# A change to a kernel

A Trainium2 kernel in raw Bass. Each change is traced through the code before it is run; then its result is given, and at the end why.

## The inputs

From the reference program:

~~~python
kernel_name = 'mk_adj_ffn_d1_adj_r2_925aa3'
_drawn_inputs = setup_inputs
def setup_inputs(seed: int=0):
    np.random.seed(seed)
    _w = jnp.asarray
    def _rec_inputs():
        import jax
        import jax.numpy as jnp
        _gk = jax.random.key(seed)
        x = -0.0003929 + 0.9999 * jax.random.normal(jax.random.fold_in(_gk, 1), (64, 128, 256), jnp.float32)
        _a = jax.random.bernoulli(jax.random.fold_in(_gk, 2), 0.0625, (128, 128))
        _a = jnp.logical_or(_a, jnp.swapaxes(_a, -1, -2))
        _a = jnp.logical_or(_a, jnp.eye(128, dtype=bool))
        _af = _a.astype(jnp.float32)
        _af = _af * jax.random.uniform(jax.random.fold_in(_gk, 3), (128, 128), jnp.float32, 0.05, 1)
        adj = _af
        return (x, adj)
    x, adj = _rec_inputs()
    def _L0_gnn_setup():
        import jax, jax.numpy as jnp
        import numpy as np
        B, N, F_IN, F_OUT = (16, 1024, 256, 256)
        key = jax.random.key(seed)
        k1, k2, k3 = jax.random.split(key, 3)
        x = jax.random.normal(k1, (B, N, F_IN), dtype=jnp.float32)
        adj = jax.random.uniform(k2, (N, N), dtype=jnp.float32)
        bound = np.sqrt(6.0 / F_OUT)
        weight = jax.random.uniform(k3, (F_IN, F_OUT), dtype=jnp.float32, minval=-bound, maxval=bound)
        bias = jnp.zeros((F_OUT,), dtype=jnp.float32)
        return {'x': x, 'adj': adj, 'weight': weight, 'bias': bias}
    _L0_gnn_all = _L0_gnn_setup()
    _L0_gnn_in = {k: v for k, v in _L0_gnn_all.items() if k in ('weight', 'bias')}
    del _L0_gnn_all
    def _L0_ffn_setup():
        import jax, jax.numpy as jnp
        import numpy as np
        D_MODEL = 256
        NUM_EXPERTS = 8
        TOP_K = 2
        FFN_MULT = 2
        HIDDEN = FFN_MULT * D_MODEL
        BATCH, SEQ = (4, 1024)
        key = jax.random.key(seed)
        k_x, k_g, k_bg, k_w1, k_w3, k_w2 = jax.random.split(key, 6)
        sd = 1.0 / np.sqrt(D_MODEL).astype(np.float32)
        sh = 1.0 / np.sqrt(HIDDEN).astype(np.float32)
        return {'x': jax.random.normal(k_x, (BATCH, SEQ, D_MODEL), dtype=jnp.float32), 'Wg': jax.random.normal(k_g, (D_MODEL, NUM_EXPERTS), dtype=jnp.float32) * sd, 'bg': jax.random.normal(k_bg, (NUM_EXPERTS,), dtype=jnp.float32) * 0.01, 'W1': jax.random.normal(k_w1, (NUM_EXPERTS, D_MODEL, HIDDEN), dtype=jnp.float32) * sd, 'W3': jax.random.normal(k_w3, (NUM_EXPERTS, D_MODEL, HIDDEN), dtype=jnp.float32) * sd, 'W2': jax.random.normal(k_w2, (NUM_EXPERTS, HIDDEN, D_MODEL), dtype=jnp.float32) * sh}
    _L0_ffn_all = _L0_ffn_setup()
    _L0_ffn_in = {k: v for k, v in _L0_ffn_all.items() if k in ('Wg', 'bg', 'W1', 'W3', 'W2')}
    del _L0_ffn_all
    return {'x': x, 'adj': adj, 'L0_gnn_weight': _L0_gnn_in['weight'], 'L0_gnn_bias': _L0_gnn_in['bias'], 'L0_ffn_Wg': _L0_ffn_in['Wg'], 'L0_ffn_bg': _L0_ffn_in['bg'], 'L0_ffn_W1': _L0_ffn_in['W1'], 'L0_ffn_W3': _L0_ffn_in['W3'], 'L0_ffn_W2': _L0_ffn_in['W2']}
def setup_inputs(seed=0):
    import zlib
    import numpy as np
    out = dict(_drawn_inputs(seed))
    spreads = {'L0_gnn_bias': (0.0, 0.1)}
    factors = {}
    for name, (base, spread) in spreads.items():
        noise = np.random.default_rng([zlib.crc32(name.encode()), seed]).standard_normal(out[name].shape)
        drawn = base * np.exp(spread * noise) if base else spread * noise
        out[name] = jnp.asarray(drawn.astype(out[name].dtype))
    for name, factor in factors.items():
        out[name] = (out[name] * factor).astype(out[name].dtype)
    return out
~~~

## The kernel

This version passes the check below. Parts that the changes do not touch are left out, as marked.

~~~python
from contextlib import ExitStack
import concourse.bass as bass
from concourse import mybir
ALU = mybir.AluOpType
ACT = mybir.ActivationFunctionType
F32 = mybir.dt.float32
F16 = mybir.dt.float16
BF16 = mybir.dt.bfloat16
I32 = mybir.dt.int32
U32 = mybir.dt.uint32
AX_X = mybir.AxisListType.X
MAX_OVER_PARTITIONS = bass.bass_isa.ReduceOp.max
P = 128
EPS = 1e-5
class Steps:
# ... lines 16 to 22 left out
    def link(self, instruction):
        self.mark(instruction)
        self.wait()
    def restart(self, at):
        self.at, self.done = at, 0
def build(nc, x, adj, gnn_w, gnn_b, wg, bg, w1, w3, w2, out):
    B, N, D = x.shape
    E, _, HID = w1.shape
    T = B * N
    TOP = 2
    assert N == P and D == 2 * P and HID == 4 * P and T % (4 * P) == 0
    KC = D // P
    HC = HID // P
    G = 4
    NG = T // (G * P)
# ... lines 38 to 46 left out
    LEAD = 7
    ROUTED = LEAD - 1
    EARLY = ROUTED * PER_GROUP - (E - 1)
    PER_STEP = 2
    SQUARES, CUTS = 4, 4
    PAIR = 2
    FIRST_CUT = SQUARES
    assert HC * D == PIECE and PAIR * SQUARES == E and PAIR * CUTS == E and FIRST_CUT + CUTS == LEAD + 1
    INTERLEAVED = PER_STEP * (NG - 2 - LEAD)
    assert (NG - LEAD) % 2 == 1 and INTERLEAVED < EARLY and (NT - EARLY) % 2 == 0
    X_SCALE = 2.0 ** 11
    DVE_LINKS = {"cut": 36, "tiles": 36}
    ROUTER = 4
# ... lines 60 to 64 left out
    with ExitStack() as ctx:
        def sb(name, shape, dt):
            return ctx.enter_context(nc.sbuf_tensor(name, shape, dt))
        def sem(name):
            return ctx.enter_context(nc.semaphore(name))
# ... lines 70 to 72 left out
        before = sb("before", [P, P], BF16)
        ones = sb("ones", [P, P], BF16)
# ... lines 75 to 82 left out
        bias_row = sb("bias_row", [1, 3, D], F32)
        bias_cut = sb("bias_cut", [1, 3, D], BF16)
        bias3 = sb("bias3", [3, D], BF16)
        wg_sb = sb("wg_sb", [P, KC, E], F32)
        wg_scaled = sb("wg_scaled", [P, KC, E], F32)
# ... lines 88 to 91 left out
        squares = shared[:, :].bitcast(BF16).rearrange("p (k w) -> p k w", k=PAIR)
# ... lines 93 to 130 left out
        first = sb("first", [P, E + 1], F32)
# ... lines 132 to 138 left out
        tile_expert = sb("tile_expert", [P, NTP], F32)
        tile_tmp = sb("tile_tmp", [P, 4, NTP], F32)
        expert_tmp = sb("expert_tmp", [P, 2, E], F32)
        tile_row = sb("tile_row", [P, NTP], I32)
        tile_weights = sb("tile_weights", [P, NTP], I32)
        pad_at = sb("pad_at", [P, E], I32)
# ... lines 145 to 150 stand in the diff
        y = sb("y", [P, 2, 2, D], F32)
        target = sb("target", [P, 2, 2], U32)
        own = sb("own", [P, 2, 2], F32)
        margin = sb("margin", [P, 2, 2], F32)
        tanh = sb("tanh", [P, 2, 2], F32)
        gate = sb("gate", [P, 2, 2], F32)
        adj_loaded = sem("adj_loaded")
        gnn_loaded = sem("gnn_loaded")
        router_loaded = sem("router_loaded")
        bias_moved = sem("bias_moved")
        x_loaded = [sem(f"x_loaded{i}") for i in range(2)]
        w_loaded = [sem(f"w_loaded{i}") for i in range(SQUARES)]
# ... lines 163 to 170 left out
        dve_passed = sem("dve_passed")
        pool_step = sem("pool_step")
        dve_step = sem("dve_step")
        consts_ready = sem("consts_ready")
        degree_sum = sem("degree_sum")
        degree_root = sem("degree_root")
# ... lines 177 to 182 stand in the diff
        norm1_ready = sem("norm1_ready")
        xn_ready = sem("xn_ready")
        z_ready = sem("z_ready")
        zt_ready = sem("zt_ready")
        gnn_ready = sem("gnn_ready")
        h1_done = sem("h1_done")
# ... lines 189 to 198 left out
        picks_ready = sem("picks_ready")
        before_ready = sem("before_ready")
        places_ready = sem("places_ready")
        squares_act = sem("squares_act")
        squares_dve = sem("squares_dve")
        squares_summed = sem("squares_summed")
# ... lines 205 to 210 stand in the diff
        counts_ready = sem("counts_ready")
        pad_at_ready = sem("pad_at_ready")
        tiles_ready = sem("tiles_ready")
        x_turned = sem("x_turned")
        xt_ready = sem("xt_ready")
        own_ready = sem("own_ready")
# ... lines 217 to 229 left out
        def phase1_steps(engine, step, between, steps=None):
# ... lines 231 to 240 left out
            for n in range(SQUARES):
                step(n, n % 2, "squares")
            step(SQUARES, SQUARES % 2, "scales")
            pairs(FIRST_CUT + 1, LEAD, "cut")
            step(LEAD, LEAD % 2, "cut")
            between()
            step(LEAD + 1, (LEAD + 1) % 2, "tiles")
            step(LEAD + 2, (LEAD + 2) % 2, "tiles")
            pairs(LEAD + 3, NG - 2, "tiles")
            step(NG - 2, (NG - 2) % 2, "tiles")
            step(NG - 1, (NG - 1) % 2, "last")
            step(NG, NG % 2, "end")
        def early(n, par, k):
            return (n - (LEAD + 1)) * PER_STEP + k, ((par - (LEAD + 1)) * PER_STEP + k) % 2
        def tiles_after(engine, tile, after_first, late=lambda: None):
            for i in range(INTERLEAVED, EARLY):
                tile(i, i % 2)
                if i == INTERLEAVED:
                    after_first()
            late()
            with engine.Fori(0, (NT - EARLY) // 2 - 1) as i:
                for k in range(2):
                    tile(i * 2 + (EARLY + k), (EARLY + k) % 2)
            tile(NT - 2, (NT - 2) % 2)
            tile(NT - 1, (NT - 1) % 2)
        def is_first(n, k=1):
            return isinstance(n, int) and n < k
        block = ctx.enter_context(nc.Block())
        @block.sync
        def _(sp):
            sp.dma_start(adj_sb[:, :], adj).then_inc(adj_loaded, 16)
            sp.dma_start(xg[:, 0, :, :], tokens_in[0:G * P, :].rearrange("(t p) d -> p t d", p=P)
                         ).then_inc(x_loaded[0], 16)
            sp.dma_start(gw_sb[:, :, :], gnn_w.rearrange("(c p) d -> p c d", p=P)).then_inc(gnn_loaded, 16)
            sp.dma_start(bias_row[:, 0, :], gnn_b.rearrange("(a d) -> a d", a=1)).then_inc(gnn_loaded, 16)
            sp.dma_start(wg_sb[:, :, :], wg.rearrange("(c p) e -> p c e", p=P)).then_inc(router_loaded, 16)
# ... lines 277 to 291 stand in the diff
                    sp.wait_ge(margin_ready, i - 1)
                at = sp.value_load(tile_row[0:1, bass.ds(i, 1)], min_val=0, max_val=E * REGION)
                sp.dma_start(xr[:, par, :, :],
# ... lines 295 to 302 stand in the diff
                                 h1[:, par, :, :]).then_inc(h1_stored[par], 16)
                    if not (isinstance(n, int) and n + 2 >= NG):
                        sp.dma_start(xg[:, par, :, :], tokens_in[bass.ds((n + 2) * (G * P), G * P), :].rearrange(
                            "(t p) d -> p t d", p=P)).then_inc(x_loaded[par], 16)
                if kind == "tiles":
                    for k in range(PER_STEP):
                        i, tile_par = early(n, par, k)
                        load_tile(i + 2, tile_par)
            def first_tiles():
                sp.wait_ge(tiles_ready, 1)
                for par in range(2):
                    sp.wait_ge(scattered[par], 16 * TOP * G * ((ROUTED + 1 - par) // 2))
                load_tile(0, 0)
                load_tile(1, 1)
            phase1_steps(sp, step, first_tiles)
            for i in range(INTERLEAVED + 2, EARLY):
                load_tile(i, i % 2)
            sp.wait_ge(pad_at_ready, 1)
            for e in range(E):
                at = sp.value_load(pad_at[0:1, e:e + 1], min_val=0, max_val=E * REGION - TILE)
                sp.dma_start(routed[bass.ds(at, TILE), :].rearrange("(c p) w -> p c w", p=P),
                             pad_rows[:, :, :]).then_inc(pads_stored, 16)
            sp.wait_ge(pads_stored, 16 * E)
            sp.wait_ge(blank_stored, 16)
            for par in range(2):
                sp.wait_ge(scattered[par], 16 * TOP * G * NG // 2)
            sp.wait_ge(tiles_ready, 2)
            with sp.Fori(0, (NT - EARLY) // 2) as i:
# ... lines 331 to 333 left out
        def _(pool):
# ... lines 335 to 338 left out
            nc.gpsimd.memset(ones[:, :], 1.0)
# ... lines 340 to 342 left out
            steps.link(nc.gpsimd.memset(pad_rows[:, :, :], 0.0))
# ... lines 344 to 364 left out
            def low_parts(n, par):
                for t in range(G):
                    pool.wait_ge(high_ready, n * G + t + 1)
                    nc.gpsimd.tensor_tensor(rows16[:, par, t, D:2 * D], xn2[:, par, t, :], rows16[:, par, t, 0:D],
                                            ALU.subtract).then_inc(low_ready, 1)
# ... lines 370 to 378 left out
            def add(i, par):
                pool.wait_ge(y_ready, i + 1)
                if not is_first(i):
# ... lines 382 to 387 left out
            def step(n, par, kind):
                if kind == "tiles":
                    low_parts(n - 1, 1 - par)
                    if is_first(n, LEAD + 2):
                        scatter(n - 2, par)
                    else:
                        i, tile_par = early(n, par, 0)
                        add(i - 1, 1 - tile_par)
                    add(*early(n, par, 0))
# ... lines 397 to 402 left out
                if kind == "end":
                    low_parts(n - 1, 1 - par)
                    add(INTERLEAVED - 1, (INTERLEAVED - 1) % 2)
                    scatter(n - 1, 1 - par)
                    return
                if not is_first(n):
                    low_parts(n - 1, 1 - par)
                if not is_first(n, 2):
# ... lines 411 to 416 left out
            tiles_after(pool, add, lambda: None, lambda: stored(NG))
            pool.wait_ge(y_added, NT * 32)
        @block.scalar
        def _(act):
# ... lines 421 to 435 left out
            def tile(i, par, turn_next=True, between=lambda hc: None):
                def high(hc):
                    act.wait_ge(hid_ready, i * HC + hc + 1)
                    nc.scalar.copy(hh[:, par, 0, hc, :], hid[:, hc, :]).then_inc(hid_high, 1)
                if not is_first(i, 2):
                    act.wait_ge(down_ready, i - 1)
                for hc in range(HC):
                    act.wait_ge(up_ready, i * HC + hc + 1)
                    if not (is_first(i) and hc < 2):
                        act.wait_ge(hid_ready, i * HC + hc - 1)
                    nc.scalar.activation(silu[:, hc % 2, :], bank[hc][:, 0:TILE], ACT.Silu,
                                         scale=silu_scale[:, 0:1]).then_inc(silu_ready, 1)
                    if hc >= 1:
                        high(hc - 1)
                    between(hc)
                high(HC - 1)
                if turn_next and not (isinstance(i, int) and i == NT - 1):
# ... lines 453 to 458 stand in the diff
                    act.wait_ge(gnn_ready, n * G + t - 1)
                nc.scalar.copy(zt[:, t % 2, :], bank[t % 2][:, 0:D]).then_inc(zt_ready, 1)
            def take_xn2(n, t):
                act.wait_ge(turned2, n * G + t + 1)
                if not (is_first(n) and t < 2):
                    act.wait_ge(logits_ready, n * G + t - 1)
                nc.scalar.copy(xn2t[:, t % 2, :], bank[t % 2][:, 0:D]).then_inc(xn2t_ready, 1)
            def normalise2(n, par, tiles=range(G)):
                act.wait_ge(norm2_ready, n + 1)
                if not is_first(n, 2):
# ... lines 469 to 473 left out
            def high_parts(n, par, tiles=range(G)):
                if not is_first(n, 2):
# ... lines 476 to 479 left out
            def square_weights(n, pieces):
# ... lines 481 to 483 left out
                for k, j in pieces:
                    at = (n * PAIR + k + 1) * SLOT + j * PIECE
                    nc.scalar.activation(squares[:, k, j * PIECE:(j + 1) * PIECE], weights[:, at:at + PIECE],
# ... lines 487 to 497 left out
            def lead_step(n, par, kind):
# ... lines 499 to 501 left out
                def square(*pieces):
                    if kind == "squares":
# ... lines 504 to 507 left out
                if not is_first(n):
# ... lines 509 to 513 left out
                if not is_first(n):
# ... lines 515 to 519 left out
                if not is_first(n):
# ... lines 521 to 527 left out
                if not is_first(n):
# ... lines 529 to 536 left out
            def step(n, par, kind):
# ... lines 538 to 548 left out
                    take_xn2(n - 1, 3)
                    normalise2(n, par)
                    high_parts(n - 1, 1 - par)
                elif kind == "end":
                    take_xn2(n - 1, 0)
                    take_xn2(n - 1, 1)
# ... lines 555 to 560 stand in the diff
                        if not is_first(n, LEAD + 2):
                            normalise2(n - 1, 1 - par, [hc])
                    take_z(n, 0)
                    take_z(n, 1)
                    if not is_first(n, LEAD + 2):
                        root(n - 1, 1, stats2_ready, std2_ready)
                    take_z(n, 2)
# ... lines 568 to 573 stand in the diff
                    turn_x(*early(n, par, 1))
                    take_xn2(n - 1, 2)
                    take_xn2(n - 1, 3)
                    high_parts(n - 1, 1 - par)
                    tile(*early(n, par, 1), False, lambda hc: normalise1(n + 1, 1 - par, [hc]))
                else:
                    lead_step(n, par, kind)
            phase1_steps(act, step, lambda: None)
            tiles_after(act, tile, lambda: None)
        @block.vector
        def _(dve):
            steps = Steps(dve, dve_step)
            link, mark = steps.link, steps.mark
            dve.wait_ge(adj_loaded, 16)
            link(nc.vector.tensor_reduce(degree[:, 0:1], adj_sb[:, :], AX_X, ALU.add))
            nc.vector.tensor_scalar(degree[:, 1:2], degree[:, 0:1], 2.0 ** -126, None, ALU.max).then_inc(degree_sum, 1)
            mark(nc.vector.tensor_scalar(degree[:, 0:1], degree[:, 0:1], 0.0, None, ALU.is_gt))
            dve.wait_ge(degree_root, 1)
            link(nc.vector.reciprocal(degree[:, 3:4], degree[:, 2:3]))
# ... lines 593 to 606 stand in the diff
            def stats_of(src, which, ready):
                for t in range(G):
                    mark(nc.vector.bn_aggr(mean_var[:, which, t, :], stats[:, which, t, :]))
                steps.wait()
                nc.vector.tensor_scalar(mean_var[:, which, :, 1], mean_var[:, which, :, 1], EPS, None, ALU.add
                                        ).then_inc(ready, 1)
# ... lines 613 to 619 left out
            def inverse(n, which, std_ready, ready, scale):
                dve.wait_ge(std_ready, n + 1)
                link(nc.vector.reciprocal(inv_std[:, which, :], std[:, which, :]))
                if scale != 1.0:
                    link(nc.vector.tensor_scalar(inv_std[:, which, :], inv_std[:, which, :], scale, None, ALU.mult))
                nc.vector.scalar_tensor_tensor(shift[:, which, :], mean_var[:, which, :, 0], -1.0,
                                               inv_std[:, which, :], ALU.mult, ALU.mult).then_inc(ready, 1)
            def residual(n, par, tiles=range(G)):
                if not is_first(n, 2):
# ... lines 629 to 643 left out
            def route(n, par):
                dve.wait_ge(logits_ready, (n + 1) * G)
                nc.vector.tensor_tensor(
                    logits[:, :, :], bank[ROUTER][:, 0:G * E].rearrange("p (t e) -> p t e", t=G),
# ... lines 648 to 663 left out
                if not is_first(n, 2):
# ... lines 665 to 667 left out
                nc.vector.tensor_tensor(rows[:, par, :, MARGIN], top8[:, :, 0], top8[:, :, 1], ALU.subtract)
# ... lines 669 to 671 left out
                link(nc.vector.tensor_reduce(picks_sum[:, :], picks[:, :, :].rearrange("p t e -> p e t"),
                                             AX_X, ALU.add))
                mark(nc.vector.tensor_scalar(token[:, :], token[:, :], G * P, None, ALU.add))
                if not is_first(n):
# ... lines 676 to 678 left out
            def places(n, par):
                dve.wait_ge(before_ready, n + 1)
                link(nc.vector.tensor_tensor(place[:, :, :], bank[ROUTER][:, 0:G * E].rearrange("p (t e) -> p t e", t=G),
                                             region_of[:, :].unsqueeze(1).to_broadcast([P, G, E]), ALU.add))
                for k in range(TOP):
                    mark(nc.vector.tensor_tensor(place_of[:, k, :, :], onehot[:, k, :, :], place[:, :, :], ALU.mult))
                steps.wait()
                link(nc.vector.tensor_reduce(slot_of[:, :, :], place_of[:, :, :, :], AX_X, ALU.add))
                nc.vector.tensor_copy(slot_index[:, par, :, :], slot_of[:, :, :]).then_inc(places_ready, 1)
            def scales():
                one = Steps(dve, scale_step)
                dve.wait_ge(root_ready, 1)
                one.link(nc.vector.tensor_scalar(low2[:, :].bitcast(I32), norm[:, 2:3].bitcast(I32),
                                                 0x7F800000, None, ALU.bitwise_and))
                one.link(nc.vector.tensor_scalar(inv2[:, :].bitcast(I32), low2[:, :].bitcast(I32),
                                                 0x7F800000, None, ALU.bitwise_xor))
                nc.vector.tensor_scalar(w_scale[:, :], inv2[:, :], 2.0 ** 12, None, ALU.mult)
                nc.vector.tensor_scalar(silu_scale[:, :], low2[:, :], 2.0 ** -13 / X_SCALE, None, ALU.mult)
                nc.vector.tensor_scalar(up_scale[:, :], inv2[:, :], 2.0 ** -9 / X_SCALE, None, ALU.mult)
                one.link(nc.vector.tensor_tensor(cube2[:, :], low2[:, :], low2[:, :], ALU.mult))
                one.link(nc.vector.scalar_tensor_tensor(y_scale[:, :], cube2[:, :], 2.0 ** -19, low2[:, :],
                                                        ALU.mult, ALU.mult))
                dve.sem_inc(w_low, 3)
            def low_weights(n, pieces):
                for piece in pieces:
                    e, j = (n - FIRST_CUT) * PAIR + piece // 3, piece % 3
                    dve.wait_ge(w_high, e * 3 + (j + 1))
                    nc.vector.scalar_tensor_tensor(
                        halves[:, bass.ds(e * (2 * SLOT) + (2 * j + 1) * PIECE, PIECE)],
                        weights[:, bass.ds((e + 1) * SLOT + j * PIECE, PIECE)], w_scale[:, 0:1],
                        halves[:, bass.ds(e * (2 * SLOT) + 2 * j * PIECE, PIECE)], ALU.mult, ALU.subtract
                    ).then_inc(w_low, 1)
            table = Steps(dve, table_step)
            def shared_out(c0, c1, number, taken, start):
                n = c1 - c0
                table.link(nc.vector.tensor_tensor(upto[:, :, :], up_to[:, :, :],
                                                   number[:, :].unsqueeze(1).to_broadcast([P, E, E]), ALU.mult))
                table.link(nc.vector.tensor_reduce(ends[:, :], upto[:, :, :], AX_X, ALU.add))
                table.link(nc.vector.tensor_tensor(
# ... lines 718 to 720 left out
                table.link(nc.vector.tensor_tensor(past_coef[:, 0:n, :], past[:, 0:n, :],
                                                   taken[:, :].unsqueeze(1).to_broadcast([P, n, E]), ALU.mult))
                table.link(nc.vector.tensor_reduce(tile_tmp[:, 0, 0:n], past_coef[:, 0:n, :], AX_X, ALU.add))
                table.mark(nc.vector.tensor_tensor(tile_tmp[:, 1, 0:n], tile_no[:, 0:n], tile_tmp[:, 0, 0:n],
                                                   ALU.subtract))
                table.link(nc.vector.tensor_scalar(tile_tmp[:, 2, 0:n], tile_expert[:, c0:c1], float(E),
                                                   float(TILE), ALU.is_lt, ALU.mult))
                table.link(nc.vector.scalar_tensor_tensor(tile_tmp[:, 3, 0:n], tile_tmp[:, 1, 0:n], start,
                                                          tile_tmp[:, 2, 0:n], ALU.add, ALU.mult))
                nc.vector.scalar_tensor_tensor(tile_row[:, c0:c1], tile_expert[:, c0:c1], float(REGION),
                                               tile_tmp[:, 3, 0:n], ALU.mult, ALU.add)
                nc.vector.tensor_scalar(tile_weights[:, c0:c1], tile_expert[:, c0:c1], float(E - 1),
                                        float(2 * SLOT), ALU.min, ALU.mult).then_inc(tiles_ready, 1)
            def counted(times, dst, rounding):
                dve.wait_ge(counts_ready, times)
                table.link(nc.vector.tensor_copy(count[:, :], bank[ROUTER if times == 2 else SUM][:, 0:E]))
                if times == 2:
                    table.link(nc.vector.tensor_tensor(expert_tmp[:, 0, :], count[:, :], region_of[:, :], ALU.add))
                    nc.vector.tensor_copy(pad_at[:, :], expert_tmp[:, 0, :]).then_inc(pad_at_ready, 1)
                table.link(nc.vector.tensor_scalar(count_i[:, 0, :], count[:, :], float(rounding), None, ALU.add))
                table.link(nc.vector.tensor_scalar(count_i[:, 1, :], count_i[:, 0, :], TILE.bit_length() - 1, None,
                                                   ALU.logical_shift_right))
                table.link(nc.vector.tensor_copy(dst[:, :], count_i[:, 1, :]))
            def early_table():
                counted(1, full, 0)
                shared_out(0, EARLY, full, full, 0.0)
                table.mark(nc.vector.memset(first[:, E:E + 1], 0.0))
                table.link(nc.vector.tensor_tensor(expert_tmp[:, 0, :], full[:, :], ends[:, :], ALU.subtract))
                table.link(nc.vector.tensor_scalar(expert_tmp[:, 1, :], expert_tmp[:, 0, :], float(EARLY), 0.0,
                                                   ALU.add, ALU.max))
                table.link(nc.vector.tensor_tensor(first[:, 0:E], expert_tmp[:, 1, :], full[:, :], ALU.min))
            def late_table():
                counted(2, whole, TILE - 1)
                table.mark(nc.vector.tensor_tensor(left[:, :], whole[:, :], first[:, 0:E], ALU.subtract))
                table.link(nc.vector.tensor_tensor(coef[:, :], whole[:, :], first[:, 1:E + 1], ALU.subtract))
                shared_out(EARLY, NT, left, coef, first[:, 0:1])
            def read_meta(i, par):
                dve.wait_ge(rows_loaded[par], (i - par) * 8 + 16)
                if not is_first(i, 2):
                    dve.wait_ge(y_added, (i - 1) * 32)
                nc.vector.tensor_copy(target[:, par, :], xr[:, par, :, TOKEN].bitcast(I32))
                nc.vector.tensor_scalar(own[:, par, :], xr[:, par, :, FIRST], tile_expert[:, bass.ds(i, 1)], 2.0,
                                        ALU.is_equal, ALU.mult).then_inc(own_ready, 1)
# ... lines 764 to 775 stand in the diff
                    nc.vector.scalar_tensor_tensor(hid[:, hc, :], bank[hc][:, TILE:2 * TILE], up_scale[:, 0:1],
                                                   silu[:, hc % 2, :], ALU.mult, ALU.mult).then_inc(hid_ready, 1)
                    if hc >= 1:
                        low(hc - 1)
                low(HC - 1)
                read_meta(i, par)
                if not is_first(i):
                    scale_y(i - 1, 1 - par)
                dve.wait_ge(tanh_ready, i + 1)
                nc.vector.tensor_scalar(gate[:, par, :], tanh[:, par, :], 1.0, y_scale[:, 0:1], ALU.add, ALU.mult
                                        ).then_inc(gate_ready, 1)
            def scale_y(i, par):
                dve.wait_ge(gate_ready, i + 1)
                dve.wait_ge(down_ready, i + 1)
                for c in range(2):
                    last = nc.vector.tensor_scalar(y[:, par, c, :], bank[DOWN[par]][:, c * D:(c + 1) * D],
                                                   gate[:, par, c:c + 1], None, ALU.mult)
# ... lines 793 to 799 stand in the diff
                        low_weights(n, pieces)
                def square(k):
                    if kind != "squares":
                        return
                    dve.wait_ge(w_loaded[n], 48 * PAIR)
                    if n >= 1:
                        dve.wait_ge(squares_summed, n)
                    piece = weights[:, (n * PAIR + k + 2) * SLOT - PIECE:(n * PAIR + k + 2) * SLOT]
                    nc.vector.tensor_tensor(squares[:, k, SLOT - PIECE:SLOT], piece, piece, ALU.mult
                                            ).then_inc(squares_dve, 1)
                statistics1(n + 1, 1 - par)
                if not is_first(n, 2):
# ... lines 812 to 814 left out
                if not is_first(n, 2):
                    places(n - 2, par)
# ... lines 817 to 819 left out
                if kind == "scales":
                    dve.wait_ge(squares_summed, SQUARES)
                    nc.vector.tensor_reduce(norm[:, 0:1], bank[SUM][:, :], AX_X, ALU.max).then_inc(sum_taken, 1)
                    dve.wait_ge(sum_taken, 1)
                    nc.vector.tensor_scalar(norm[:, 1:2], norm[:, 0:1], 1.05, 2.0 ** -60, ALU.mult, ALU.max
                                            ).then_inc(norm_ready, 1)
                residual(n, par, range(2, G))
                inverse(n, 1, std2_ready, norm2_ready, X_SCALE)
# ... lines 828 to 832 left out
            def step(n, par, kind):
                if kind == "last":
                    inverse(n - 1, 1, std2_ready, norm2_ready, X_SCALE)
                    residual(n, par)
                    inverse(n, 1, std2_ready, norm2_ready, X_SCALE)
                    route(n - 1, 1 - par)
                    places(n - 1, 1 - par)
                elif kind == "end":
                    route(n - 1, 1 - par)
                elif kind == "tiles":
                    residual(n, par, range(0, 2))
                    if not is_first(n, LEAD + 2):
                        inverse(n - 1, 1, std2_ready, norm2_ready, X_SCALE)
                    statistics1(n + 1, 1 - par)
                    if is_first(n, LEAD + 2):
                        places(n - 2, par)
                    residual(n, par, range(2, G))
# ... lines 850 to 867 stand in the diff
            pe.wait_ge(consts_ready, 1)
# ... lines 869 to 875 stand in the diff
                    mm = nc.tensor.matmul(bank[t % 2][:, c * P:(c + 1) * P], xn[:, par, t, c * P:(c + 1) * P],
                                          adj_t[:, :], start=True, stop=True)
                mm.then_inc(z_ready, 1)
            def gnn(n, t):
# ... lines 880 to 885 stand in the diff
                    mm = nc.tensor.matmul(o, zt[:, t % 2, c * P:(c + 1) * P], gw_sb[:, c, :],
                                          start=False, stop=(c == KC - 1))
                mm.then_inc(gnn_ready, 1)
            def turn2(n, par, t):
                pe.wait_ge(xn2_ready, n * G + t + 1)
                for c in range(KC):
                    mm = nc.tensor.transpose(bank[t % 2][:, c * P:(c + 1) * P],
                                             xn2[:, par, t, c * P:(c + 1) * P], ident32[:, :])
# ... lines 894 to 899 stand in the diff
                    mm = nc.tensor.matmul(bank[ROUTER][:, t * E:(t + 1) * E], xn2t[:, t % 2, c * P:(c + 1) * P],
                                          wg_scaled[:, c, :], start=(c == 0), stop=(c == KC - 1))
                mm.then_inc(logits_ready, 1)
            def picks_before(n, par):
                pe.wait_ge(picks_ready, n + 1)
                o = bank[ROUTER]
                nc.tensor.matmul(o[:, 0:G * E], before[:, :], picks[:, :, :].rearrange("p t e -> p (t e)"),
                                 start=True, stop=False)
                for t in range(G - 1):
                    nc.tensor.matmul(o[:, (t + 1) * E:G * E], ones[:, :],
                                     picks[:, t, :].unsqueeze(1).to_broadcast([P, G - 1 - t, E]),
                                     start=False, stop=False)
                nc.tensor.matmul(o[:, 0:G * E], ones[:, :], running[:, par, :].unsqueeze(1).to_broadcast([P, G, E]),
                                 start=False, stop=True).then_inc(before_ready, 1)
            def sum_squares(n):
                for k in range(PAIR):
                    pe.wait_ge(squares_act, (n * PAIR + k + 1) * 2)
                    pe.wait_ge(squares_dve, n * PAIR + k + 1)
                    for j in range(SLOT // 512):
                        mm = nc.tensor.matmul(bank[SUM][:, :], ones[:, :], squares[:, k, j * 512:(j + 1) * 512],
                                              start=(n == 0 and k == 0 and j == 0),
                                              stop=(n == SQUARES - 1 and k == PAIR - 1 and j == SLOT // 512 - 1))
                mm.then_inc(squares_summed, 1)
            def counts(groups, in_bank):
                pe.wait_ge(running_ready, groups)
                pe.wait_ge(places_ready, groups)
                nc.tensor.matmul(bank[in_bank][:, 0:E], ones[:, :], running[:, groups % 2, :], start=True, stop=True
                                 ).then_inc(counts_ready, 1)
            def turn_x(i, par):
                pe.wait_ge(rows_loaded[par], (i - par) * 8 + 16)
                if not is_first(i):
# ... lines 931 to 940 left out
            def down(i, par):
                w = pe.value_load(tile_weights[0:1, bass.ds(i, 1)], min_val=0, max_val=(E - 1) * 2 * SLOT)
                pe.wait_ge(hid_low, (i + 1) * HC)
                if not is_first(i, 2):
                    pe.wait_ge(y_ready, i - 1)
                for c in range(2):
                    terms = [(hc, a, b) for hc in range(HC) for a, b in ((0, 0), (0, 1), (1, 0))]
                    for j, (hc, a, b) in enumerate(terms):
                        mm = nc.tensor.matmul(bank[DOWN[par]][:, c * D:(c + 1) * D],
                                              hh[:, par, a, hc, c * P:(c + 1) * P],
# ... lines 951 to 962 stand in the diff
                        terms = [(k, a, b) for k in range(KC) for a, b in ((0, 0), (0, 1), (1, 0))]
                        for j, (k, a, b) in enumerate(terms):
                            mm = nc.tensor.matmul(
                                bank[hc][:, side * TILE:(side + 1) * TILE],
                                halves[:, bass.ds(w + ((2 * side + a) * PIECE + k * HID + hc * P), P)],
                                xt[:, par, b, k, :], start=(j == 0), stop=(j == len(terms) - 1))
                    mm.then_inc(up_ready, 1)
                if turn_next and not (isinstance(i, int) and i == NT - 1):
                    turn_x(i + 1, 1 - par)
                if not is_first(i):
                    down(i - 1, 1 - par)
# ... lines 974 to 991 left out
            def step(n, par, kind):
                if kind == "end":
                    finish(n - 1, 1 - par, lambda: turn_x(INTERLEAVED, INTERLEAVED % 2))
                elif kind == "last":
                    gnn_products(n, par, lambda t: banks_free(INTERLEAVED - 1) if t == 0 else None)
                    finish(n - 1, 1 - par)
                    picks_before(n - 1, 1 - par)
                elif kind == "tiles":
                    def before_gnn(t):
                        if t == 0 and not is_first(n, LEAD + 2):
                            banks_free(early(n, par, 0)[0] - 1)
                        if t == 2 and is_first(n, LEAD + 2):
                            picks_before(n - 2, par)
                        if t == 3:
                            turn_x(*early(n, par, 0))
                    gnn_products(n, par, before_gnn)
                    if is_first(n, LEAD + 2):
                        pe.wait_ge(tiles_ready, 1)
                        pe.wait_ge(w_low, 3 * E + 3)
                    i, tile_par = early(n, par, 0)
                    tile(i, tile_par, False, (n + 1) * G)
# ... lines 1013 to 1020 stand in the diff
                        if t != 2:
                            return
                        if not is_first(n, 2):
                            picks_before(n - 2, par)
                        if kind == "scales":
                            sum_squares(n - 1)
                    gnn_products(n, par, before_gnn)
                    if kind == "squares" and n >= 1:
# ... lines 1029 to 1039 stand in the diff
def kernel(**inputs):
    import numpy as _np
    import concourse.bacc as _bacc
    from concourse import mybir as _mybir
    from concourse.bass_utils import run_bass_kernel_spmd as _run
    nc = _bacc.Bacc("TRN2", target_bir_lowering=False, num_devices=1)
# ... lines 1046 to 1055 left out
~~~

## The check

Each version is built for the chip and then run in the instruction-level simulator with its race detector on. The run must end, and the outputs must be finite and agree with the reference within bounds. A version can fail by a data race, a semaphore race, a deadlock, NaN or inf, wrong values, a read of memory that it has not written, or a refusal by the build. The simulator fills memory that was never written with NaN and refuses most reads of bytes that still belong to an earlier tile.

## Change 1, to the kernel above

~~~diff
--- before.py
+++ after.py
@@ -145,6 +145,7 @@
         xr = sb("xr", [P, 2, 2, ROW], F32)
         xr16 = xr[:, :, :, :].bitcast(F16)
         xt = sb("xt", [P, 2, 2, KC, TILE], F16)
+        silu_of_one = sb("silu_of_one", [P, 1], F32)
         silu = sb("silu", [P, 2, TILE], F32)
         hid = shared[:, 0:HC * TILE].rearrange("p (c s) -> p c s", c=HC)
         hh = shared[:, HC * TILE:].bitcast(F16).rearrange("p (i a c s) -> p i a c s", i=2, a=2, c=HC)
@@ -177,6 +178,7 @@
         adj_half = sem("adj_half")
         adj_turned = sem("adj_turned")
         bias_cut_ready = sem("bias_cut_ready")
+        wg_ready = sem("wg_ready")
         setup_ready = sem("setup_ready")
         stats1_ready = sem("stats1_ready")
         std1_ready = sem("std1_ready")
@@ -205,6 +207,7 @@
         norm_ready = sem("norm_ready")
         root_ready = sem("root_ready")
         running_ready = sem("running_ready")
+        silu_loaded = sem("silu_loaded")
         scales_ready = sem("scales_ready")
         w_high = sem("w_high")
         w_low = sem("w_low")
@@ -277,15 +280,16 @@
             sp.dma_start(bg_sb[:, :], bg.partition_broadcast(P)).then_inc(router_loaded, 16)
             sp.dma_start(xg[:, 1, :, :], tokens_in[G * P:2 * G * P, :].rearrange("(t p) d -> p t d", p=P)
                          ).then_inc(x_loaded[1], 16)
-            sp.wait_ge(bias_cut_ready, 1)
-            for j in range(3):
-                sp.dma_start(bias3[j:j + 1, :], bias_cut[:, j, :]).then_inc(bias_moved, 16)
             def load_weights(n):
                 for e in range(n * PAIR, (n + 1) * PAIR):
                     for j, (w, c) in enumerate(((w1, KC), (w3, KC), (w2, HC))):
                         at = (e + 1) * SLOT + j * PIECE
                         sp.dma_start(weights[:, at:at + PIECE].rearrange("p (c h) -> p c h", c=c),
                                      w[e].rearrange("(c p) h -> p c h", p=P)).then_inc(w_loaded[n], 16)
+            load_weights(0)
+            sp.wait_ge(bias_cut_ready, 1)
+            for j in range(3):
+                sp.dma_start(bias3[j:j + 1, :], bias_cut[:, j, :]).then_inc(bias_moved, 16)
             def load_tile(i, par):
                 if not is_first(i, 2):
                     sp.wait_ge(x_turned, i - 1)
@@ -295,8 +299,8 @@
                              routed[bass.ds(at, TILE), :].rearrange("(c p) w -> p c w", p=P)
                              ).then_inc(rows_loaded[par], 16)
             def step(n, par, kind):
-                if kind == "squares":
-                    load_weights(n)
+                if kind == "squares" and n + 1 < SQUARES:
+                    load_weights(n + 1)
                 if kind != "end":
                     sp.wait_ge(h1_done, (n + 1) * G)
                     sp.dma_start(out[bass.ds(n * (G * P), G * P), :].rearrange("(t p) d -> p t d", p=P),
@@ -453,6 +457,10 @@
                     turn_x(i + 1, 1 - par)
                 act.wait_ge(margin_ready, i + 1)
                 nc.scalar.activation(tanh[:, par, :], margin[:, par, :], ACT.Tanh, scale=0.5).then_inc(tanh_ready, 1)
+            def load_silu(n, first=False):
+                if not first:
+                    act.wait_ge(silu_loaded, n - LEAD - 1)
+                nc.scalar.activation(silu_of_one[:, :], ones[:, 0:1], ACT.Silu).then_inc(silu_loaded, 1)
             def take_z(n, t):
                 act.wait_ge(z_ready, n * G + t + 1)
                 if not (is_first(n) and t < 2):
@@ -555,6 +563,7 @@
                     turn_x(INTERLEAVED, INTERLEAVED % 2)
                     take_xn2(n - 1, 2)
                     take_xn2(n - 1, 3)
+                    load_silu(n)
                     high_parts(n - 1, 1 - par)
                 elif kind == "tiles":
                     def fill(hc):
@@ -568,6 +577,7 @@
                     take_z(n, 3)
                     root(n + 1, 0, stats1_ready, std1_ready)
                     turn_x(*early(n, par, 0))
+                    load_silu(n, is_first(n, LEAD + 2))
                     tile(*early(n, par, 0), False, fill)
                     take_xn2(n - 1, 0)
                     take_xn2(n - 1, 1)
@@ -593,14 +603,6 @@
             link(nc.vector.tensor_tensor(degree[:, 1:2], degree[:, 3:4], degree[:, 0:1], ALU.mult))
             nc.vector.tensor_scalar(adj_sb[:, :], adj_sb[:, :], degree[:, 1:2], None, ALU.mult
                                     ).then_inc(adj_half, 1)
-            dve.wait_ge(gnn_loaded, 32)
-            for j in range(2):
-                link(nc.vector.tensor_copy(bias_cut[:, j, :], bias_row[:, j, :]))
-                link(nc.vector.tensor_tensor(bias_row[:, j + 1, :], bias_row[:, j, :], bias_cut[:, j, :],
-                                             ALU.subtract))
-            nc.vector.tensor_copy(bias_cut[:, 2, :], bias_row[:, 2, :]).then_inc(bias_cut_ready, 1)
-            dve.wait_ge(router_loaded, 32)
-            nc.vector.tensor_scalar(wg_scaled[:, :, :], wg_sb[:, :, :], 1.0 / X_SCALE, None, ALU.mult)
             dve.wait_ge(adj_turned, 1)
             nc.vector.tensor_scalar(adj_t[:, :], bank[TURN][:, 0:P], degree[:, 1:2], None, ALU.mult
                                     ).then_inc(setup_ready, 1)
@@ -764,12 +766,14 @@
                 dve.wait_ge(own_ready, i + 1)
                 nc.vector.scalar_tensor_tensor(margin[:, par, :], own[:, par, :], 1.0, xr[:, par, :, MARGIN],
                                                ALU.subtract, ALU.mult).then_inc(margin_ready, 1)
-            def tile(i, par, turn_next=True):
+            def tile(i, par, turn_next=True, midway=lambda: None):
                 def low(hc):
                     dve.wait_ge(hid_high, i * HC + hc + 1)
                     nc.vector.tensor_tensor(hh[:, par, 1, hc, :], hid[:, hc, :], hh[:, par, 0, hc, :],
                                             ALU.subtract).then_inc(hid_low, 1)
                 for hc in range(HC):
+                    if hc == 2:
+                        midway()
                     dve.wait_ge(silu_ready, i * HC + hc + 1)
                     if not is_first(i):
                         dve.wait_ge(hid_low, (i - 1) * HC + hc + 1)
@@ -793,7 +797,16 @@
                 last.then_inc(y_ready, 1)
             dve.wait_ge(consts_ready, 1)
             statistics1(0, 0)
+            dve.wait_ge(gnn_loaded, 32)
+            for j in range(2):
+                link(nc.vector.tensor_copy(bias_cut[:, j, :], bias_row[:, j, :]))
+                link(nc.vector.tensor_tensor(bias_row[:, j + 1, :], bias_row[:, j, :], bias_cut[:, j, :],
+                                             ALU.subtract))
+            nc.vector.tensor_copy(bias_cut[:, 2, :], bias_row[:, 2, :]).then_inc(bias_cut_ready, 1)
             inverse(0, 0, std1_ready, norm1_ready, 1.0)
+            dve.wait_ge(router_loaded, 32)
+            nc.vector.tensor_scalar(wg_scaled[:, :, :], wg_sb[:, :, :], 1.0 / X_SCALE, None, ALU.mult
+                                    ).then_inc(wg_ready, 1)
             def lead_step(n, par, kind):
                 def low(*pieces):
                     if kind in ("scales", "cut"):
@@ -850,18 +863,17 @@
                     inverse(n + 1, 0, std1_ready, norm1_ready, 1.0)
                     tile(*early(n, par, 0))
                     route(n - 1, 1 - par)
-                    tile(*early(n, par, 1))
-                    places(n - 1, 1 - par)
+                    tile(*early(n, par, 1), midway=lambda: places(n - 1, 1 - par))
                 else:
                     lead_step(n, par, kind)
             def table_and_route():
                 early_table()
                 route(LEAD - 1, (LEAD - 1) % 2)
-            def places_and_table():
+            def last_places():
                 places(NG - 1, (NG - 1) % 2)
-                late_table()
             phase1_steps(dve, step, table_and_route, steps)
-            tiles_after(dve, tile, places_and_table)
+            tiles_after(dve, lambda i, par: tile(i, par, midway=last_places if is_first(i, INTERLEAVED + 1) else lambda: None),
+                        late_table)
             scale_y(NT - 1, (NT - 1) % 2)
         @block.tensor
         def _(pe):
@@ -869,7 +881,6 @@
             pe.wait_ge(adj_half, 1)
             nc.tensor.transpose(bank[TURN][:, 0:P], adj_sb[:, :], ident32[:, :]).then_inc(adj_turned, 1)
             pe.wait_ge(setup_ready, 1)
-            pe.wait_ge(bias_moved, 48)
             def z(n, par, t):
                 pe.wait_ge(xn_ready, n * G + t + 1)
                 for c in range(KC):
@@ -880,6 +891,8 @@
                 pe.wait_ge(zt_ready, n * G + t + 1)
                 if not (is_first(n) and t < 2):
                     pe.wait_ge(h1_done, n * G + t - 1)
+                if is_first(n) and t == 0:
+                    pe.wait_ge(bias_moved, 48)
                 o = bank[2 + t % 2][:, 0:D]
                 nc.tensor.matmul(o, ones[0:3, :], bias3[:, :], start=True, stop=False)
                 for c in range(KC):
@@ -894,6 +907,8 @@
                 mm.then_inc(turned2, 1)
             def router(n, t):
                 pe.wait_ge(xn2t_ready, n * G + t + 1)
+                if is_first(n) and t == 0:
+                    pe.wait_ge(wg_ready, 1)
                 if t == 0 and not is_first(n):
                     pe.wait_ge(places_ready, n)
                 for c in range(KC):
@@ -951,12 +966,14 @@
                                               halves[:, bass.ds(w + ((4 + b) * PIECE + hc * D), D)],
                                               start=(j == 0), stop=(j == len(terms) - 1))
                 mm.then_inc(down_ready, 1)
-            def tile(i, par, turn_next=True, h1_taken=None):
+            def tile(i, par, turn_next=True, h1_taken=None, midway=lambda: None):
                 w = pe.value_load(tile_weights[0:1, bass.ds(i, 1)], min_val=0, max_val=(E - 1) * 2 * SLOT)
                 pe.wait_ge(xt_ready, i + 1)
                 for hc in range(HC):
                     if not is_first(i):
                         pe.wait_ge(hid_ready, (i - 1) * HC + hc + 1)
+                    if hc == 2:
+                        midway()
                     if hc == 2 and h1_taken is not None:
                         pe.wait_ge(h1_done, h1_taken)
                     for side in range(2):
@@ -1013,8 +1030,7 @@
                     pe.wait_ge(hid_ready, i * HC + 2)
                     finish(n - 1, 1 - par, lambda: turn_x(*early(n, par, 1)))
                     i, tile_par = early(n, par, 1)
-                    tile(i, tile_par, False)
-                    picks_before(n - 1, 1 - par)
+                    tile(i, tile_par, False, midway=lambda: picks_before(n - 1, 1 - par))
                     pe.wait_ge(hid_ready, i * HC + 2)
                 else:
                     def before_gnn(t):
@@ -1029,11 +1045,11 @@
                         sum_squares(n - 1)
                     if not is_first(n):
                         finish(n - 1, 1 - par)
-            def last_counts():
+            def last_picks():
                 picks_before(NG - 1, (NG - 1) % 2)
-                counts(NG, ROUTER)
             phase1_steps(pe, step, lambda: counts(ROUTED, SUM))
-            tiles_after(pe, tile, last_counts, lambda: pe.wait_ge(tiles_ready, 2))
+            tiles_after(pe, lambda i, par: tile(i, par, midway=last_picks if is_first(i, INTERLEAVED + 1) else lambda: None),
+                        lambda: counts(NG, ROUTER), lambda: pe.wait_ge(tiles_ready, 2))
             down(NT - 1, (NT - 1) % 2)
 _INS = ["x", "adj", "L0_gnn_weight", "L0_gnn_bias", "L0_ffn_Wg", "L0_ffn_bg", "L0_ffn_W1", "L0_ffn_W3", "L0_ffn_W2"]
 PAD_ROWS = 2 * P
~~~

### Trace

1. The hunks in order.
 - `silu_of_one` [P,1] F32 is a new SBUF tensor.
 - `wg_ready` and `silu_loaded` are new semaphores.
 - SP: `load_weights(0)` moves before the wait on `bias_cut_ready`. In "squares" steps it now loads `n + 1`.
 - ACT: `load_silu` is defined. It is called in the "end" branch and in the "tiles" branch.
 - DVE: the bias cut (`bias_row`, `bias_cut`) and `wg_scaled` move after `statistics1(0, 0)`. `wg_scaled` now increments `wg_ready`.
 - DVE: `tile` gains `midway`, and `places` runs at hc == 2. `last_places` runs inside tile INTERLEAVED, and `late_table` runs after it.
 - PE: the wait on `bias_moved` moves into the first `gnn`. The first `router` waits on `wg_ready`. `picks_before` (bank ROUTER) runs midway in the tile. `counts(NG, ROUTER)` becomes the after-first step.

2. Sizes. x is (64, 128, 256), so T = 8192 and NG = 8192 / 512 = 16. LEAD = 7, and INTERLEAVED = 2 * (16 - 2 - 7) = 14. The assertion `(NG - LEAD) % 2 == 1` gives 9, which is odd.

3. Bias path. Does anything read `bias3` too early? `bias_cut` is written on DVE by linked steps and ends with `.then_inc(bias_cut_ready, 1)`. SP waits for that and issues three DMAs, 48 in all. `gnn(0, 0)` waits for `bias_moved` 48 before the matmul on `bias3`, and later calls follow on the same PE stream. `z` reads only `xn` and `adj_t`. Can it cycle? DVE needs `gnn_loaded` 32, whose DMAs SP issues before any wait shown. PE reaches `gnn` through `norm1_ready`, which DVE gives after the bias cut and which needs nothing from SP's later work. No cycle arises.

4. `wg_scaled`. DVE waits for `router_loaded` 32, scales, and increments `wg_ready`. The printed reader is `router`, whose first call waits for `wg_ready` 1. That orders the write before the read.

5. Weight loads. `load_weights(0)` runs up front, then steps 0, 1 and 2 load 1, 2 and 3. `n + 1 < SQUARES` stops at 3, so each n in 0..3 is loaded once. Each has its own semaphore `w_loaded[n]`, and six DMAs give 96 = 48 * PAIR, the full total, so a wait for it means that all the data has landed. The destinations `(e + 1) * SLOT + j * PIECE` are disjoint between n. Some users of SLOT 0 and the allocation of `weights` are left out. Nothing printed writes those slots earlier.

6. `midway` on DVE and PE at a "tiles" step. DVE runs `route(n - 1)` before its second tile, so `picks_ready` does not depend on that tile. PE reaches hc == 2 after waiting for `hid_ready` of the previous tile, which DVE has passed, and issues `picks_before(n - 1)` into bank 4. DVE at hc == 2 waits for `before_ready` n, and PE has products for hc 0 and 1 already issued, so DVE gets there. PE for hc 2 and 3 waits only for hid of tile i - 1. The two midways therefore meet without a cycle. The tile writes `bank[0..3]`. The ROUTER bank's next use, `router(n, 0)`, waits for `places_ready` n, which is the last read by `places`.

7. The end of routing. `route(15)` runs in DVE's "end" step. Tile 14 is the first tile of `tiles_after`, and `is_first(i, 15)` holds for i = 14 only, since ints 15 and up fail and the values of this Fori are not ints. PE then runs `counts(NG, ROUTER)`, waiting for `places_ready` 16. That comes from DVE at hc == 2 of tile 14, which waits for nothing from counts. `late_table` follows and waits for `counts_ready` 2. The order is consistent.

8. `load_silu`, operands. The input `ones[:, 0:1]` is BF16, written by the Pool memset, and the output is [P,1] F32 in SBUF. Both are legal for ScalarE. By n = 8 PE has used `ones` in many products that ACT's own waits follow. The repeated writes of `silu_of_one` are ordered by ACT's wait on its own earlier increments, provided that the count is right.

9. `load_silu`, counts. The wait is `act.wait_ge(silu_loaded, n - LEAD - 1)`, that is n - 8, and each call adds 1 after its wait. "tiles" steps are `step(LEAD + 1)` = 8, `step(LEAD + 2)` = 9, `pairs(LEAD + 3, NG - 2)`, and `step(NG - 2)` = 14. The body of `pairs` is left out. Since 14 is stepped explicitly after it and INTERLEAVED = 2 * 7 tiles, it covers 10..13.
 - n = 8: `is_first(8, 9)` is true, so there is no wait, and the count becomes 1.
 - n = 9: the wait for 1 is met, and the count becomes 2.
 - n = 10: the wait for 2 is met, and the count becomes 3.
 - n = 13: the wait for 5 is met, and the count becomes 6.
 - n = 14: the wait for 6 is met, and the count becomes 7.
 - n = 15, kind "last": does this branch call it? Its shown tail is `take_xn2(n - 1, 3)`, `normalise2(n, par)`, `high_parts(n - 1, 1 - par)`. The function is new and the diff adds only two calls, one under "end" and one under "tiles". Unchanged left-out lines cannot call it, so the count stays 7.
 - n = 16, kind "end": `step(NG, NG % 2, "end")` leads to `load_silu(n)` with first=False. The wait is for 16 - 7 - 1 = 8 and the count is 7.

10. Could another increment supply the eighth? `silu_loaded` is incremented only by the activation in `load_silu`. The missing increment belongs to the activation queued behind this same wait on ACT. Nothing on another engine touches the name, so ACT stops here for ever.

11. Consequences. ACT does not reach `high_parts(15)` or `tile(14)`. Pool waits in `low_parts(15)` for `high_ready`, DVE waits for `silu_ready` of tile 14, and SP waits for `margin_ready` of tile 14. The run cannot end.

12. Ranking. The moved bias and router scaling, the earlier weight loads and the midway placement all close by printed waits. The step from 14 to 16 skips "last", while the threshold counts every step from 8. That leaves the wait one above what can ever be reached, on every schedule. No earlier race was found in the printed lines. The forecast is a hang of ScalarE in its "end" step.

Verdict before the run: it deadlocks (chance of passing: 3 in 100).

### Result

The version deadlocked.

~~~text
DeadlockException: Deadlock detected!
simulate(): machine quiescent with 12 timeline(s) still parked — deadlock:
  Core 0: ACT waits for an instruction of its own.
  The program has branches, so an instruction said to be still to come may never run.
  Core 0: ACT is stuck at I-2545 (Activation, kernel.py:463): silu_loaded (Sem159) is 7 and must be >= 8. ACT I-2545 (Activation, kernel.py:463) would add 1, but ACT is stuck at it.
  Core 0: DVE is stuck at I-4654 (EventSemaphore, just before kernel.py:780): silu_ready (Sem176) is 56 and must be >= 57. ACT I-2558 (Activation, kernel.py:450) would add 1, but comes 7 instructions after I-2545, where ACT is stuck; 27 more instructions would add to it.
  Core 0: PE is stuck at I-9831 (Matmult, kernel.py:941): places_ready (Sem152) is 15 and must be >= 16. DVE I-4669 (TensorCopy, kernel.py:689) would add 1, but comes 
~~~

## Trying a fix

Steps 9 and 10 found this fault: ACT at I-2545 (kernel.py:463) sees `silu_loaded` 7 and needs 8, since step 15 makes no call. The "end" call must ask for 7; passing `n - 1` there leaves the correct "tiles" counts alone.

~~~diff
--- before.py
+++ after.py
@@ -564,5 +564,5 @@
                     take_xn2(n - 1, 2)
                     take_xn2(n - 1, 3)
-                    load_silu(n)
+                    load_silu(n - 1)
                     high_parts(n - 1, 1 - par)
                 elif kind == "tiles":
~~~

At n = 16 the wait becomes 15 - 7 - 1 = 7, which the calls of steps 8 to 14 supply, and it still counts every earlier write of `silu_of_one`. No semaphore or space is added. The risk is a fault hidden behind the hang: `last_picks`, `last_places` and the second count now run for the first time. Their printed waits close in order, so a pass is likely. Chance of passing: 91 in 100.

The patched version passed the check.

The pass confirms that a last wait for 7 frees ScalarE and that the check finds no other fault behind the hang; the patched version was not run on a chip. The patch cures the fault, adds no order and gives up nothing of the change. The forecast says that `last_picks` would "now run for the first time". PE had already run it: it was stuck in `counts(NG, ROUTER)`, which follows tile 14.

## Why change 1 failed

A wait on a semaphore that only its own instruction stream increments must ask for no more than the increments issued before it. The rule comes from the code's arithmetic and the message. Before the change neither `load_silu` nor its semaphore existed, so the gap between the last "tiles" step and "end" met no count. A chip would hang too: the Trainium skill's page "Debugging Trainium Hangs" names unsatisfiable semaphore waits as a usual cause.

The trace in hindsight. The forecast of a hang was right. Step 9 decided it by counting the calls from n = 8 to n = 16, and step 10 excluded any other source of the increment. Step 9 relied on the left-out body of `pairs` for n = 10 to 13, and on the left-out part of the "last" branch holding no call to a new function; the count in the message agrees with both. Step 5 left the users of SLOT 0 and the allocation of `weights` open, and the patched version, which keeps the earlier loads, settles that for the checker. It likewise settles the closings in steps 3, 4, 6 and 7 on the moved bias cut, `wg_ready` and the midway placements. Step 11's account of DVE matches the message.

To carry over. When a wait threshold is computed from a step number, count the calls that really increment the semaphore, including any step kind between the loop and the tail that makes no call, and compare at the tail call.
